# A change to a kernel

A Trainium2 kernel in raw Bass. Each change is traced through the code before it is run; then its result is given, and at the end why.

## The inputs

The reference program's inputs, by name, type and shape:

~~~text
x: float32 [64, 64, 128]
ctx_1024: float32 [64, 64, 128]
g_xattn: float32 [1]
g_ffn: float32 [1]
L0_xattn_ln1_g: float32 [128]
L0_xattn_ln1_b: float32 [128]
L0_xattn_ln2_g: float32 [128]
L0_xattn_ln2_b: float32 [128]
L0_xattn_Wq: float32 [128, 128]
L0_xattn_Wk: float32 [128, 128]
L0_xattn_Wv: float32 [128, 128]
L0_xattn_Wfc: float32 [128, 128]
L0_ffn_Wg: float32 [128, 8]
L0_ffn_Ws1: float32 [128, 256]
L0_ffn_Ws3: float32 [128, 256]
L0_ffn_Ws2: float32 [256, 128]
L0_ffn_We1: float32 [8, 128, 256]
L0_ffn_We3: float32 [8, 128, 256]
L0_ffn_We2: float32 [8, 256, 128]
~~~

## The kernel

This version passes the check below. Parts that the changes do not touch are left out, as marked.

~~~python
from contextlib import ExitStack
import concourse.bass as bass
from concourse import mybir
ALU = mybir.AluOpType
ACT = mybir.ActivationFunctionType
AX_X = mybir.AxisListType.X
F32 = mybir.dt.float32
F32R = mybir.dt.float32r
P = 128
EPS = 1e-5
def gated_attention_and_experts(nc, x, ctx_in, g_xattn, g_ffn, ln1_g, ln1_b, ln2_g, ln2_b,
                                wq, wk, wv, wfc, wg, ws1, ws3, ws2, we1, we3, we2, out, w_dram):
    B, L, D = x.shape
    E, _, F = we1.shape
    HEADS = 16
    HD = D // HEADS
    SCALE = float(HD) ** -0.5
    NT = B * L // P
    HG = HEADS // 2
    CG = HG * HD
    NE = E + 1
    FH = F // P
    CH = 4
    NC = NT // CH
    CT = CH * P
    UP = 2 * F
    WUP = NE * UP
    WALL = WUP + NE * FH * D
    WSL = 2 * P
    SPLITS = WALL // WSL
    WS_FROM = NT - 1 - SPLITS
    HT = NT // 2
    VW = 2 * HD + 2
    NHP = HEADS // 2
    assert B % 2 == 0 and L == 64 and D == P and WALL % WSL == 0 and 0 < WS_FROM < 6 and HT * E == P and NC % 2 == 0
    xt = x.rearrange("(t b) l d -> (b l) t d", b=2)
    ct = ctx_in.rearrange("(t b) l d -> (b l) t d", b=2)
    ot = out.rearrange("(t b) l d -> (b l) t d", b=2)
    with ExitStack() as stack:
        def sb(name, shape, dt=F32):
            return stack.enter_context(nc.sbuf_tensor(name, shape, dt))
        def sem(name):
            return stack.enter_context(nc.semaphore(name))
        x_sb = sb("x_sb", [P, NT, D])
        c_sb = sb("c_sb", [P, NT, D])
        w_raw = sb("w_raw", [P, WALL])
        w_hi = sb("w_hi", [P, WALL], F32R)
        w_lo = sb("w_lo", [P, WALL], F32R)
# ... lines 49 to 58 left out
        gate3 = sb("gate3", [P, 1])
        ident = sb("ident", [P, P])
        head_ab = sb("head_ab", [P, 2, HG])
        head_mask = sb("head_mask", [P, HG])
        stats = sb("stats", [P, 2, 6])
        mv = sb("mv", [P, 2, 2, 2])
        var_eps = sb("var_eps", [P, 2])
        var_x = sb("var_x", [P, 1])
        var_b_eps = sb("var_b_eps", [P, 2])
        rstd_b = sb("rstd_b", [P, 2, 2])
        scale_in = sb("scale_in", [P, 2, 2])
        minus_half = sb("minus_half", [P, 2])
        eps = sb("eps", [P, 2])
        norm = sb("norm", [P, 2, 2, D])
        sT = sb("sT", [P, 2, D])
        tT = sb("tT", [P, 2, D])
        k_st = sb("k_st", [P, 2, 2, L])
        k_mask = sb("k_mask", [P, 2, 2, HG, L])
        qT = sb("qT", [P, 2, P])
        v_mov = sb("v_mov", [P, 2, NHP, 2, VW])
        row_max = sb("row_max", [P, 2, HEADS])
        prob = sb("prob", [P, 2, HEADS, L])
        probT = sb("probT", [P, 2, NHP, P])
        inv_sum = sb("inv_sum", [P, NHP, 2])
        attn = sb("attn", [P, 2, D])
        attnT = sb("attnT", [P, 2, D])
        stats2 = sb("stats2", [P, 6])
        mv2 = sb("mv2", [P, 2, 2])
        xT_f32 = sb("xT_f32", [P, 2, D])
        xn2 = sb("xn2", [P, 2, D])
        order = sb("order", [P, E])
        top1 = sb("top1", [P, NT])
        top2 = sb("top2", [P, NT])
        rank = sb("rank", [P, NT])
        share = sb("share", [P, NT])
        wgt = sb("wgt", [P, NT, E])
        wb = [t[:, 0:CH * E * P].rearrange("p (k e q) -> p k e q", k=CH, e=E)
              for t in (w_raw, c_sb[:, :, :].rearrange("p t d -> p (t d)"))]
        prob_flat = prob[:, :, :, :].rearrange("p b h k -> p (b h k)")
        h = prob_flat[:, 0:FH * CT].rearrange("p (f q) -> p f q", f=FH)
        uw = prob_flat[:, FH * CT:2 * FH * CT].rearrange("p (f q) -> p f q", f=FH)
        yT = k_mask[:, 0, :, :, :].rearrange("p a h k -> p (a h k)")[:, 0:CT]
        h_hi = sb("h_hi", [P, 2, FH, CT], F32R)
        h_lo = sb("h_lo", [P, 2, FH, CT], F32R)
        def routing_place(half, k):
            return c_sb[:, k, :] if half == 0 else probT[:, 0, k, :]
        def by_tile(v):
            return v.rearrange("p (t e) -> p t e", e=E)
        WGT_T = 5
        ps = stack.enter_context(nc.psum_tensor("ps", [P, 8, 512], F32))
        p_in = ps[:, 0, 0:2 * D].rearrange("p (a d) -> p a d", a=2)
        p_x2 = ps[:, 0, 2 * D:3 * D]
        p_x2_late = ps[:, 6, 0:D]
        p_q = ps[:, 1, 0:P]
        p_v = ps[:, 1, 256:256 + 2 * CG].rearrange("p (a h d) -> p a h d", a=2, d=HD)
        p_s = ps[:, 2:4, :].rearrange("p g (h k) -> p (g h) k", k=L)
        p_pT = ps[:, 4:6, :]
        p_o = ps[:, 6, 0:NHP * 2 * VW].rearrange("p (h b v) -> p h b v", h=NHP, b=2)
        p_out = ps[:, 7, 0:D]
        p_k = ps[:, 7, D:D + P]
        p_wT = ps[:, 7, D:D + P]
        p_logit = ps[:, 7, 2 * D:2 * D + NT * E].rearrange("p (t e) -> p t e", e=E)
        x_in = [sem(f"x_in{i}") for i in range(4)]
        c_in = [sem(f"c_in{i}") for i in range(4)]
        w_in = sem("w_in")
        small_in = sem("small_in")
        w_all_in = sem("w_all_in")
        out_done = sem("out_done")
        ident_zero = sem("ident_zero")
        consts_ready = sem("consts_ready")
        mask_step = sem("mask_step")
        mask_ready = sem("mask_ready")
        v_static = sem("v_static")
        gate_ready = sem("gate_ready")
        stats_done = sem("stats_done")
# ... lines 134 to 141 left out
        k_ready = sem("k_ready")
        qv_ready = sem("qv_ready")
        k_out = sem("k_out")
        q_out = sem("q_out")
        v_out = sem("v_out")
        k_masked = sem("k_masked")
        s_ready = sem("s_ready")
        max_done = sem("max_done")
        s_shifted = sem("s_shifted")
        exp_done = sem("exp_done")
        prob_turned = sem("prob_turned")
        probT_done = sem("probT_done")
        o_ready = sem("o_ready")
        inv_done = sem("inv_done")
        attn_ready = sem("attn_ready")
        attn_turned = sem("attn_turned")
        attnT_ready = sem("attnT_ready")
        fc_ready = sem("fc_ready")
        x2_ready = sem("x2_ready")
        stats2_done = sem("stats2_done")
        aggr2_done = sem("aggr2_done")
        xT_f32_ready = sem("xT_f32_ready")
        xn2_ready = sem("xn2_ready")
        xn2_turned = sem("xn2_turned")
        xT_lo_ready = sem("xT_lo_ready")
        w_hi_ready = sem("w_hi_ready")
        w_split = sem("w_split")
        logits_ready = sem("logits_ready")
        gate_exp = sem("gate_exp")
        route = sem("route")
        g_ready = sem("g_ready")
        u_ready = sem("u_ready")
# ... lines 174 to 179 left out
        wgt_turned = sem("wgt_turned")
        wgtT_ready = sem("wgtT_ready")
        wgt_stored = sem("wgt_stored")
        wb_first = sem("wb_first")
# ... lines 184 to 189 left out
        FIRST, LAST = -3, NT + 5
        LOOP_FROM = 6
        LOOP_TO = LOOP_FROM + 2 * ((NT - 3 - LOOP_FROM) // 2)
        def attention_steps(eng, step, first, unit):
            for t in range(FIRST, LOOP_FROM):
                step(t, t % 2)
            with eng.Fori(0, (LOOP_TO - LOOP_FROM) // 2) as j:
                for u in range(2):
                    step(j * 2 + (LOOP_FROM + u), (LOOP_FROM + u) % 2)
            for t in range(LOOP_TO, LAST + 1):
                step(t, t % 2)
                if t == NT:
                    first()
                if NT < t < LAST:
                    unit(0, t - NT - 1, True)
        def within(i):
            return not isinstance(i, int) or 0 <= i < NT
        def reused(i, n=2):
            return not isinstance(i, int) or i >= n
        UNITS = 2 * NE
        EARLY = LAST - NT - 1
        def expert_units(unit, eng):
            for n in range(EARLY, UNITS):
                unit(0, n, True)
            with eng.Fori(1, NC // 2 - 1) as j:
                for n in range(UNITS):
                    unit(j, n, True)
            for n in range(UNITS):
                unit(NC // 2 - 1, n, n < UNITS - 1)
        def chunk_half(n):
            n = n % UNITS
            return n if n < 2 else (n - 2) // E
        def chunk_of(j, n):
            return (j + n // UNITS) * 2 + chunk_half(n)
        def expert_of(n):
            return E if n % UNITS < 2 else (n - 2) % E
        def chunk_before(j, n, slots):
            if n == E + 2 + slots:
                return j * 2
            if n == slots and not (isinstance(j, int) and j == 0):
                return j * 2 - 1
            return None
        def up_bank(f, which):
            return 2 * (1 - f) + which
        def w_up(w, e, which, f):
            at = e * UP + which * F + f * P
            return w[:, at:at + P]
        def w_down(w, e, f):
            at = WUP + (e * FH + f) * D
            return w[:, at:at + D]
        def xT_tile(t, i):
            flat = t[:, :, :].rearrange("p c t -> p (c t)")
            return flat[:, i * P:(i + 1) * P] if isinstance(i, int) else flat[:, bass.ts(i, P)]
        def splits(t):
            return not isinstance(t, int) or WS_FROM <= t < WS_FROM + SPLITS
        def w_slice(t):
            t = t - WS_FROM
            return slice(t * WSL, (t + 1) * WSL) if isinstance(t, int) else bass.ts(t, WSL)
        ROUTE_PARTS = 5
        EXP_STEP = NT - 4
        ROUTE_STEP = NT - 3
        TURN_STEP = NT + 1
        EXP_SLOT = 4
        ROUTE_SLOT = 5
        TURN_SLOT = 11
        def x2_bank(t):
            return p_x2_late if isinstance(t, int) and t > NT else p_x2
        IN_FROM = [0, 4, LOOP_FROM + 2, 20]
        @block.sync
        def _(sp):
            for k, (i0, i1) in enumerate(zip(IN_FROM, IN_FROM[1:] + [NT])):
                sp.dma_start(c_sb[:, i0:i1, :], ct[:, i0:i1, :]).then_inc(c_in[k], 16)
                sp.dma_start(x_sb[:, i0:i1, :], xt[:, i0:i1, :]).then_inc(x_in[k], 16)
                if k == 0:
                    sp.wait_ge(small_in, 16 * 7)
                    sp.wait_ge(w_in, 64)
            up = w_raw[:, 0:WUP].rearrange("p (e w f) -> p e w f", e=NE, w=2)
            down = w_raw[:, WUP:WALL].rearrange("p (e d) -> p e d", e=NE * FH)
            sp.dma_start(up[:, 0:E, 0, :], we1.rearrange("e d f -> d e f")).then_inc(w_all_in, 16)
            sp.dma_start(up[:, 0:E, 1, :], we3.rearrange("e d f -> d e f")).then_inc(w_all_in, 16)
            sp.dma_start(up[:, E, 0, :], ws1).then_inc(w_all_in, 16)
            sp.dma_start(up[:, E, 1, :], ws3).then_inc(w_all_in, 16)
            sp.dma_start(down[:, 0:E * FH, :], we2.rearrange("e (h f) d -> f (e h) d", f=P)).then_inc(w_all_in, 16)
            sp.dma_start(down[:, E * FH:NE * FH, :], ws2.rearrange("(h f) d -> f h d", f=P)).then_inc(w_all_in, 16)
            def store_weights(half):
                sp.wait_ge(wgtT_ready, half + 1)
                rows = w_dram[half * HT:(half + 1) * HT, :, :].rearrange("t e q -> (t e) q")
                sp.dma_start(rows, routing_place(half, WGT_T)).then_inc(wgt_stored, 16)
            store_weights(0)
            sp.wait_ge(w_split, SPLITS)
            for c in range(NC + 2):
                if c < NC:
                    if c == 2:
                        store_weights(1)
                    if c in (0, NC // 2):
                        sp.wait_ge(wgt_stored, 16 if c == 0 else 32)
                    if c >= 2:
                        units = (c // 2 - 1) * UNITS + (E + 2 if c % 2 == 0 else UNITS)
                        sp.wait_ge(uw_done, FH * units)
                    src = w_dram[c * CH:(c + 1) * CH, :, :]
                    if c == 0:
                        some, rest = src[:, 0:2, :], src[:, 2:E, :]
                        sp.dma_start(wb[0][:, :, 0:2, :], some.partition_broadcast(P)).then_inc(wb_first, 16)
                        sp.dma_start(wb[0][:, :, 2:E, :], rest.partition_broadcast(P)).then_inc(wb_in[0], 16)
                    else:
                        sp.dma_start(wb[c % 2], src.partition_broadcast(P)).then_inc(wb_in[c % 2], 16)
                if c >= 2:
                    o = slice((c - 2) * CH, (c - 1) * CH)
                    sp.wait_ge(result_ready, c - 1)
                    sp.dma_start(ot[:, o, :], x_sb[:, o, :]).then_inc(out_done, 16)
            sp.wait_ge(out_done, 16 * NC)
        @block.gpsimd
        def _(pool):
            pool.memset(ident[:, :], 0.0).then_inc(ident_zero, 1)
            pool.memset(head_ab[:, :, :], 1.0).then_inc(mask_step, 1)
            pool.wait_ge(ident_zero, 1)
# ... lines 306 to 308 left out
            pool.affine_select(out=head_ab[:, :, :], in_=head_ab[:, :, :], compare_op=ALU.is_ge, fill=0.0, base=0,
                               pattern=[[-CG, 2], [-HD, HG]], channel_multiplier=1).then_inc(mask_step, 1)
            pool.wait_ge(mask_step, 2)
            pool.affine_select(out=head_ab[:, :, :], in_=head_ab[:, :, :], compare_op=ALU.is_ge, fill=0.0,
                               base=HD - 1, pattern=[[CG, 2], [HD, HG]], channel_multiplier=-1).then_inc(mask_step, 1)
            pool.wait_ge(mask_step, 3)
            pool.tensor_tensor(head_mask[:, :], head_ab[:, 0, :], head_ab[:, 1, :], ALU.add).then_inc(mask_ready, 1)
# ... lines 316 to 322 left out
            SC = 6
            def variance_late(i, b):
                pool.wait_ge(aggr2_done, i + 1)
                pool.tensor_tensor(var_b_eps[:, 1:2], mv2[:, b, 1:2], eps[:, 0:1], ALU.add).then_inc(var2_done, 1)
                pool.wait_ge(var2_done, i + 1)
            def scale_late(i, b):
                pool.wait_ge(xn2_ready, i - 1)
                pool.tensor_tensor(rstd_b[:, b, 1:2], var_b_eps[:, 1:2], minus_half[:, 1:2],
                                   ALU.pow).then_inc(tail_step, 1)
                pool.wait_ge(tail_step, i - (NT - 6) + 1)
            def step(t, b):
# ... lines 334 to 336 left out
                if within(i):
# ... lines 338 to 346 left out
                    pool.wait_ge(scale_step, at + 2)
                    pool.tensor_tensor(var_x[:, :], mv[:, b, 1, 1:2], one, ALU.mult).then_inc(scale_step, 1)
                    pool.wait_ge(scale_step, at + 3)
                    pool.tensor_tensor(var_x[:, :], var_x[:, :], one, ALU.mult).then_inc(scale_step, 1)
                    pool.wait_ge(scale_step, at + 4)
                    pool.tensor_tensor(var_b_eps[:, 0:1], var_x[:, :], eps[:, 0:1], ALU.add).then_inc(scale_step, 1)
                if within(i2) and not (isinstance(t, int) and t > NT):
                    variance_late(i2, b)
                if within(i):
# ... lines 356 to 361 left out
                    pool.wait_ge(scale_step, at + 6)
                    pool.tensor_tensor(one, rstd_b[:, b, 0:1], one, ALU.mult).then_inc(scale_ready, 1)
                    pool.wait_ge(scale_ready, i + 1)
                elif within(i2) and t <= NT:
                    scale_late(i2, b)
                i = t + 1
                if within(i):
# ... lines 369 to 372 left out
                    pool.tensor_tensor(k_mask[:, m, :, :, :],
                                       k_st[:, m, :, :].unsqueeze(2).broadcast_to(shape),
                                       head_mask[:, :].unsqueeze(1).unsqueeze(3).broadcast_to(shape),
                                       ALU.mult).then_inc(k_masked, 1)
                i = t - 5
                if within(i):
# ... lines 379 to 390 left out
            def low(j, n):
                u = j * UNITS + n
                m = n % 2
                for f in range(FH):
                    pool.wait_ge(h_hi_done, u * FH + f + 1)
                    pool.tensor_tensor(h_lo[:, m, f, :], h[:, f, :], h_hi[:, m, f, :].bitcast(F32),
                                       ALU.subtract).then_inc(h_lo_done, 1)
            def unit(j, n, more):
                if more:
                    low(j, n + 1)
# ... lines 401 to 403 left out
        def _(act):
# ... lines 405 to 412 left out
            act.activation(gate[:, :], gate_raw[:, :], ACT.Tanh).then_inc(gate_ready, 1)
            def gate_exponentials(half):
                act.activation(by_tile(routing_place(half, 0)), p_logit[:, half * HT:(half + 1) * HT, :], ACT.Exp,
                               scale=-1.0).then_inc(gate_exp, 1)
            def take_weights(half):
                act.wait_ge(wgt_turned, half + 1)
                act.activation(routing_place(half, WGT_T), p_wT, ACT.Copy).then_inc(wgtT_ready, 1)
            def step(t, b):
                m = 1 - b
                i = t - 1
                if within(i):
                    act.wait_ge(s_shifted, i + 1)
                    act.activation(prob[:, m, :, :], prob[:, m, :, :], ACT.Exp, scale=SCALE).then_inc(exp_done, 1)
                if within(t):
                    if isinstance(t, int) and t == 0:
                        act.wait_ge(v_static, 2)
                    if reused(t):
                        act.wait_ge(o_ready, t - 1)
                    for s in range(2):
                        r = slice(L * s, L * s + L)
                        last = act.activation(v_mov[r, b, :, :, HD * s:HD * s + HD],
                                              p_v[r, :, :, :].rearrange("p a h d -> p h a d"), ACT.Copy)
                    last.then_inc(v_out, 1)
                i = t + 1
                if within(i):
                    act.wait_ge(norm_turned, i + 1)
                    if reused(i):
                        act.wait_ge(qv_ready, i - 1)
                    act.activation(sT[:, m, :], p_in[:, 0, :], ACT.Identity, bias=ln_sb[:, 1:2], scale=ln_sb[:, 0:1])
                    act.activation(tT[:, m, :], p_in[:, 1, :], ACT.Identity, bias=ln_sb[:, 3:4],
                                   scale=ln_sb[:, 2:3]).then_inc(sT_ready, 1)
                if within(t + 1):
                    act.wait_ge(k_ready, t + 2)
                if within(t - 2):
                    act.wait_ge(attn_turned, t - 1)
                if isinstance(t, int) and t == EXP_STEP:
                    gate_exponentials(0)
                if isinstance(t, int) and t == TURN_STEP:
                    take_weights(0)
                i = t + 1
                if within(i):
                    if reused(i):
                        act.wait_ge(k_masked, i - 1)
                    act.activation(k_st[:, m, :, :].rearrange("p s k -> p (s k)"), p_k, ACT.Copy).then_inc(k_out, 1)
                i = t - 2
                if within(i):
                    if reused(i):
                        act.wait_ge(fc_ready, i - 1)
                    act.activation(attnT[:, b, :], p_out, ACT.Copy).then_inc(attnT_ready, 1)
                i = t - 1
                if within(i):
                    for half in range(2):
                        act.wait_ge(prob_turned, i * 2 + half + 1)
                        if reused(i) and half == 0:
                            act.wait_ge(o_ready, i - 1)
                        pairs = slice(half * NHP // 2, (half + 1) * NHP // 2)
                        act.activation(probT[:, m, pairs, :].rearrange("p h q -> p (h q)"), p_pT[:, half, :],
                                       ACT.Copy).then_inc(probT_done, 1)
                i = t + 1
                if within(i):
                    act.wait_ge(qv_ready, i + 1)
                    if reused(i):
                        act.wait_ge(s_ready, i - 1)
                    act.activation(qT[:, m, :], p_q, ACT.Copy).then_inc(q_out, 1)
                i = t - 5
                if within(i):
                    act.wait_ge(xn2_turned, i + 1)
                    act.activation(xT_tile(xT_hi, i), x2_bank(t), ACT.Copy)
                    if reused(i):
                        act.wait_ge(xT_lo_ready, i - 1)
                        act.wait_ge(logits_ready, i - 1)
                    act.activation(xT_f32[:, m, :], x2_bank(t), ACT.Copy).then_inc(xT_f32_ready, 1)
                if splits(t):
                    if isinstance(t, int) and t == WS_FROM:
                        act.wait_ge(w_all_in, 96)
                    s = w_slice(t)
                    act.activation(w_hi[:, s], w_raw[:, s], ACT.Copy).then_inc(w_hi_ready, 1)
            def silu(j, n):
                u = j * UNITS + n
                for f in range(FH):
                    act.wait_ge(g_ready, u * FH + f + 1)
                    act.activation(ps[:, up_bank(f, 0), :], ps[:, up_bank(f, 0), :], ACT.Silu).then_inc(silu_done, 1)
            def high(j, n):
                u = j * UNITS + n
                m = n % 2
                for f in range(FH):
                    act.wait_ge(h_done, u * FH + f + 1)
                    if not (isinstance(j, int) and j == 0 and n < 2):
                        act.wait_ge(y_ready, u - 1)
                    act.activation(h_hi[:, m, f, :], h[:, f, :], ACT.Copy).then_inc(h_hi_done, 1)
            def unit(j, n, more):
                if isinstance(j, int) and (j, n) == (0, 0):
# ... lines 505 to 511 left out
                if isinstance(j, int) and (j, n) == (0, TURN_SLOT):
                    take_weights(1)
                c = chunk_before(j, n, 0)
                if c is not None:
                    take_sums(c, chunk_half(n - 1) if n else 1, j * UNITS + n)
            def take_sums(c, m, units):
                act.wait_ge(y_ready, units)
                if not (isinstance(c, int) and c == 0):
                    act.wait_ge(y_turned, c)
                act.activation(yT, ps[:, 4 + m, :], ACT.Copy).then_inc(yT_ready, 1)
            attention_steps(act, step, lambda: silu(0, 0), unit)
            expert_units(unit, act)
            take_sums(NC - 1, 1, NC * NE)
        @block.vector
        def _(dve):
            dve.memset(v_mov[:, :, :, :, :], 0.0).then_inc(v_static, 1)
            dve.wait_ge(v_static, 1)
            dve.memset(v_mov[0:L, :, :, :, 2 * HD:2 * HD + 1], 1.0)
            dve.memset(v_mov[L:P, :, :, :, 2 * HD + 1:2 * HD + 2], 1.0).then_inc(v_static, 1)
            count = [0]
            def then(instruction):
                count[0] += 1
                instruction.then_inc(route, 1)
                dve.wait_ge(route, count[0])
            full = [P, HT, E]
            def spread(v):
                return v.unsqueeze(2).broadcast_to(full)
            def routing(half, part):
                tiles = slice(half * HT, (half + 1) * HT)
                gt, gt2, pick1, pick2, key = (by_tile(routing_place(half, k)) for k in range(5))
                late = order[:, :].unsqueeze(1).broadcast_to(full)
                def pick(scores, top, picked):
                    then(dve.tensor_tensor(key, scores, spread(top), ALU.is_equal))
                    then(dve.tensor_tensor(key, key, late, ALU.mult))
                    then(dve.tensor_reduce(rank[:, tiles], key, AX_X, ALU.max))
                    then(dve.tensor_tensor(picked, key, spread(rank[:, tiles]), ALU.is_equal))
                if part == 0:
                    if half == 0:
                        then(dve.tensor_scalar(gate3[:, :], gate[:, 1:2], 1.0 / 3.0, None, ALU.mult))
                    dve.wait_ge(gate_exp, half + 1)
                    then(dve.tensor_scalar(gt, gt, 1.0, None, ALU.add))
                    then(dve.reciprocal(gt, gt))
                    then(dve.tensor_reduce(top1[:, tiles], gt, AX_X, ALU.max))
                if part == 1:
                    dve.wait_ge(consts_ready, 2)
                    pick(gt, top1[:, tiles], pick1)
                if part == 2:
                    then(dve.scalar_tensor_tensor(out=gt2, in0=pick1, scalar=-4.0, in1=gt, op0=ALU.mult, op1=ALU.add))
                    then(dve.tensor_reduce(top2[:, tiles], gt2, AX_X, ALU.max))
                    then(dve.tensor_tensor(share[:, tiles], top1[:, tiles], top2[:, tiles], ALU.add))
                    then(dve.reciprocal(share[:, tiles], share[:, tiles]))
                if part == 3:
                    pick(gt2, top2[:, tiles], pick2)
                if part == 4:
                    then(dve.tensor_scalar(share[:, tiles], share[:, tiles], gate3[:, 0:1], None, ALU.mult))
                    then(dve.tensor_tensor(top1[:, tiles], top1[:, tiles], share[:, tiles], ALU.mult))
                    then(dve.tensor_tensor(top2[:, tiles], top2[:, tiles], share[:, tiles], ALU.mult))
                    then(dve.tensor_tensor(pick1, pick1, spread(top1[:, tiles]), ALU.mult))
                    then(dve.tensor_tensor(pick2, pick2, spread(top2[:, tiles]), ALU.mult))
                    dve.tensor_tensor(wgt[:, tiles, :], pick1, pick2, ALU.add).then_inc(wgt_ready, 1)
            def normalise(i, b):
                if within(i):
                    dve.wait_ge(scale_ready, i + 1)
                    if reused(i):
                        dve.wait_ge(norm_turned, i - 1)
                    dve.tensor_scalar(norm[:, b, 0, :], c_sb[:, i, :], mv[:, b, 0, 0:1], scale_in[:, b, 0:1],
                                      ALU.subtract, ALU.mult)
                    dve.tensor_scalar(norm[:, b, 1, :], x_sb[:, i, :], mv[:, b, 1, 0:1], scale_in[:, b, 1:2],
                                      ALU.subtract, ALU.mult).then_inc(norm_ready, 1)
            def step(t, b):
                m = 1 - b
# ... lines 583 to 595 left out
                if within(t):
                    dve.wait_ge(s_ready, t + 1)
                    if reused(t):
                        dve.wait_ge(prob_turned, (t - 1) * 2)
                    dve.tensor_reduce(row_max[:, b, :], p_s, AX_X, ALU.max).then_inc(max_done, 1)
                    dve.wait_ge(max_done, t + 1)
                    if within(i):
                        dve.wait_ge(x2_ready, i + 1)
                        if reused(i, 1):
                            dve.wait_ge(aggr2_done, i)
                    dve.tensor_tensor(prob[:, b, :, :], p_s,
                                      row_max[:, b, :].unsqueeze(2).broadcast_to([P, HEADS, L]),
                                      ALU.subtract).then_inc(s_shifted, 1)
                elif within(i):
# ... lines 610 to 624 left out
                if within(i):
                    if within(t + 2):
                        dve.wait_ge(scale_ready, t + 3)
                    else:
                        dve.wait_ge(tail_step, i - (NT - 6) + 1)
                    if reused(i):
                        dve.wait_ge(xn2_turned, i - 1)
                    dve.tensor_scalar(xn2[:, b, :], x_sb[:, i, :], mv2[:, b, 0:1], rstd_b[:, b, 1:2], ALU.subtract,
                                      ALU.mult).then_inc(xn2_ready, 1)
                i = t - 2
                if within(i):
                    dve.wait_ge(fc_ready, i + 1)
                    if isinstance(i, int) and i == 0:
                        dve.wait_ge(gate_ready, 1)
                    dve.scalar_tensor_tensor(out=x_sb[:, i, :], in0=p_out, scalar=gate[:, 0:1], in1=x_sb[:, i, :],
                                             op0=ALU.mult, op1=ALU.add).then_inc(x2_ready, 1)
                if within(t - 3):
                    dve.wait_ge(stats2_done, t - 2)
                    if reused(t - 3):
                        dve.wait_ge(xn2_ready, t - 4)
                if within(t + 3):
                    dve.wait_ge(stats_done, t + 4)
                i = t - 1
                if within(i):
                    dve.wait_ge(o_ready, i + 1)
                    for s in range(2):
                        r = slice(L * s, L * s + L)
                        last = dve.reciprocal(inv_sum[r, :, :], p_o[r, :, s, 2 * HD:VW])
                    last.then_inc(inv_done, 1)
                if within(t - 3):
                    dve.bn_aggr(mv2[:, m, :], stats2[:, :]).then_inc(aggr2_done, 1)
                if within(t + 3):
                    dve.bn_aggr(mv[:, m, 0, :], stats[:, 0, :])
                    dve.bn_aggr(mv[:, m, 1, :], stats[:, 1, :]).then_inc(aggr_done, 1)
                if within(i):
                    dve.wait_ge(inv_done, i + 1)
                    if reused(i):
                        dve.wait_ge(attn_turned, i - 1)
                    for s in range(2):
                        r = slice(L * s, L * s + L)
                        last = dve.tensor_tensor(
                            attn[r, m, :].rearrange("p (h s d) -> p h s d", s=2, d=HD),
                            p_o[r, :, s, 0:2 * HD].rearrange("p h (s d) -> p h s d", s=2),
                            inv_sum[r, :, :].unsqueeze(3).broadcast_to([L, NHP, 2, HD]), ALU.mult)
                    last.then_inc(attn_ready, 1)
            def hidden(j, n):
                u = j * UNITS + n
                e = expert_of(n)
                m = chunk_half(n)
                first = isinstance(j, int) and j == 0
                for f in range(FH):
                    dve.wait_ge(u_ready, u * FH + f + 1)
                    if e == 0 and f == 0:
                        if first and not m:
                            dve.wait_ge(wb_first, 16)
                        elif not m:
                            dve.wait_ge(wb_in[0], (j + 1) * 16)
                        else:
                            dve.wait_ge(wb_in[1], (j + 1) * 16)
                    if e == 2 and f == 0 and first and not m:
                        dve.wait_ge(wb_in[0], 16)
                    if not (first and n == 0):
                        dve.wait_ge(h_done, (u - 1) * FH + f + 1)
                    if e == E:
                        dve.tensor_scalar(uw[:, f, :], ps[:, up_bank(f, 1), :], gate3[:, 0:1], None,
                                          ALU.mult).then_inc(uw_done, 1)
                    else:
                        dve.tensor_tensor(uw[:, f, :].rearrange("p (k q) -> p k q", k=CH),
                                          ps[:, up_bank(f, 1), :].rearrange("p (k q) -> p k q", k=CH),
                                          wb[m][:, :, e, :], ALU.mult).then_inc(uw_done, 1)
                for f in range(FH):
                    dve.wait_ge(silu_done, u * FH + f + 1)
                    dve.wait_ge(uw_done, u * FH + f + 1)
                    if not (first and n == 0):
                        dve.wait_ge(h_lo_done, (u - 1) * FH + f + 1)
                    dve.tensor_tensor(h[:, f, :], ps[:, up_bank(f, 0), :], uw[:, f, :], ALU.mult).then_inc(h_done, 1)
            def add_sums(c):
                o = slice(c * CH, (c + 1) * CH) if isinstance(c, int) else bass.ts(c, CH)
                dve.wait_ge(y_turned, c + 1)
                dve.tensor_tensor(x_sb[:, o, :], ps[:, 6, :].rearrange("p (k d) -> p k d", k=CH), x_sb[:, o, :],
                                  ALU.add).then_inc(result_ready, 1)
            def unit(j, n, more):
                if more:
                    hidden(j, n + 1)
                if isinstance(j, int) and j == 0 and 0 <= n - ROUTE_SLOT < ROUTE_PARTS:
                    routing(1, n - ROUTE_SLOT)
                c = chunk_before(j, n, 1)
                if c is not None:
                    add_sums(c)
# ... lines 714 to 717 left out
        def _(pe):
            pe.wait_ge(consts_ready, 1)
            pe.wait_ge(w_in, 64)
            def turn_weights(half):
                pe.wait_ge(wgt_ready, half + 1)
                flat = wgt[:, half * HT:(half + 1) * HT, :].rearrange("p t e -> p (t e)")
                pe.transpose(p_wT, flat, ident[:, :]).then_inc(wgt_turned, 1)
            def step(t, b):
                m = 1 - b
# ... lines 727 to 732 left out
                if within(t):
                    pe.wait_ge(q_out, t + 1)
                    pe.wait_ge(k_masked, t + 1)
                    if reused(t, 1):
                        pe.wait_ge(s_shifted, t)
                if within(i):
                    if within(t - 6):
                        pe.wait_ge(xT_f32_ready, t - 5)
                    if reused(i, 1):
                        pe.wait_ge(sT_ready, i)
                    pe.wait_ge(norm_ready, i + 1)
                    pe.transpose(p_in[:, 0, :], norm[:, m, 0, :], ident[:, :])
                    pe.transpose(p_in[:, 1, :], norm[:, m, 1, :], ident[:, :]).then_inc(norm_turned, 1)
                if within(t):
                    for g in range(2):
                        for s in range(2):
                            c = slice(CG * g, CG * g + CG)
                            o = slice(L * s, L * s + L)
                            last = pe.matmul(ps[o, 2 + g, :], qT[c, b, o],
                                             k_mask[c, b, s, :, :].rearrange("p h k -> p (h k)"), start=True, stop=True)
                    last.then_inc(s_ready, 1)
                if within(t - 3) or within(t - 6):
                    pe.wait_ge(x2_ready, min(t - 2, NT) if isinstance(t, int) else t - 2)
                i = t - 6
                if within(i):
                    pe.wait_ge(xT_f32_ready, i + 1)
                    pe.matmul(p_logit[:, i, :], xT_f32[:, b, :], wg_raw[:, :], start=True,
                              stop=True).then_inc(logits_ready, 1)
                i = t + 1
                if within(i):
                    pe.wait_ge(sT_ready, i + 1)
                    if reused(i, 1):
                        pe.wait_ge(k_out, i)
                    pe.matmul(p_k, wk_sb[:, :], sT[:, m, :], start=True, stop=True).then_inc(k_ready, 1)
                if isinstance(t, int) and t == TURN_STEP:
                    turn_weights(0)
                i = t - 2
                if within(i):
                    pe.wait_ge(attn_ready, i + 1)
                    pe.transpose(p_out, attn[:, b, :], ident[:, :]).then_inc(attn_turned, 1)
                i = t - 1
                if within(i):
                    pe.wait_ge(exp_done, i + 1)
                    flat = prob[:, m, :, :].rearrange("p h k -> p (h k)")
                    for half in range(2):
                        if reused(i, 1):
                            pe.wait_ge(probT_done, i * 2 - 1 + half)
                        for hp in range(half * NHP // 2, (half + 1) * NHP // 2):
                            last = pe.transpose(ps[:, 4 + half, (hp % 4) * P:(hp % 4 + 1) * P],
                                                flat[:, hp * P:(hp + 1) * P], ident[:, :])
                        last.then_inc(prob_turned, 1)
                i = t + 1
                if within(i):
                    if reused(i, 1):
                        pe.wait_ge(v_out, i)
                    pe.matmul(p_q, wq_sb[:, :], tT[:, m, :], start=True, stop=True)
                    for s in range(2):
                        for o in range(2):
                            last = pe.matmul(p_v[L * o:L * o + L, s, :, :], sT[:, m, L * s:L * s + L],
                                             wv_sb[:, :].rearrange("p (h o d) -> p o h d", o=2, d=HD)[:, o, :, :],
                                             start=True, stop=True)
                    last.then_inc(qv_ready, 1)
                i = t - 2
                if within(i):
                    pe.wait_ge(attnT_ready, i + 1)
                    if within(t + 1):
                        pe.wait_ge(k_out, t + 2)
                    pe.matmul(p_out, attnT[:, b, :], wfc_sb[:, :], start=True, stop=True).then_inc(fc_ready, 1)
                i = t - 5
                if within(i):
                    pe.wait_ge(xn2_ready, i + 1)
                    if not within(t + 1) and reused(i, 1):
                        pe.wait_ge(xT_f32_ready, i)
                    if isinstance(t, int) and t == NT + 1:
                        pe.wait_ge(attn_ready, NT)
                    pe.transpose(x2_bank(t), xn2[:, m, :], ident[:, :]).then_inc(xn2_turned, 1)
                i = t - 1
                if within(i):
                    pe.wait_ge(v_out, i + 1)
                    pe.wait_ge(probT_done, i * 2 + 2)
                    if reused(i, 1):
                        pe.wait_ge(attn_ready, i)
                    for hp in range(NHP):
                        last = pe.matmul(p_o[:, hp, :, :].rearrange("p b v -> p (b v)"), probT[:, m, hp, :],
                                         v_mov[:, m, hp, :, :].rearrange("p b v -> p (b v)"), start=True, stop=True)
                    last.then_inc(o_ready, 1)
            def up_half(j, n, f):
                u = j * UNITS + n
                c = chunk_of(j, n)
                e = expert_of(n)
                for which, done, free in ((1, u_ready, uw_done), (0, g_ready, h_done)):
                    if not (isinstance(j, int) and (j, n) == (0, 0)):
                        pe.wait_ge(free, (u - 1) * FH + f + 1)
                    o = ps[:, up_bank(f, which), :]
                    pe.matmul(o, w_up(w_hi, e, which, f), xT_hi[:, c, :], start=True, stop=False)
                    pe.matmul(o, w_up(w_hi, e, which, f), xT_lo[:, c, :], start=False, stop=False)
                    pe.matmul(o, w_up(w_lo, e, which, f), xT_hi[:, c, :], start=False, stop=True).then_inc(done, 1)
            def up(j, n):
                for f in range(FH):
                    up_half(j, n, f)
            def down(j, n):
# ... lines 834 to 837 left out
                for f in range(FH):
                    pe.wait_ge(h_lo_done, u * FH + f + 1)
                    if f == 0 and e == E and not first:
                        pe.wait_ge(yT_ready, chunk_of(j, n) - 1)
                    o = ps[:, 4 + chunk_half(n), :]
                    head = e == E and f == 0
                    tail = e == E - 1 and f == FH - 1
                    hi = h_hi[:, m, f, :]
                    pe.matmul(o, w_down(w_hi, e, f), hi, start=head, stop=False)
                    pe.matmul(o, w_down(w_lo, e, f), hi, start=False, stop=False)
                    last = pe.matmul(o, w_down(w_hi, e, f), h_lo[:, m, f, :], start=False, stop=tail)
                last.then_inc(y_ready, 1)
            def first():
                pe.wait_ge(xT_f32_ready, NT - 4)
                up_half(0, 0, 1)
            def unit(j, n, more):
                if more:
                    up(j, n + 1)
                down(j, n)
                if isinstance(j, int) and (j, n) == (0, TURN_SLOT):
                    pe.wait_ge(gate_exp, 2)
                    turn_weights(1)
                c = chunk_before(j, n, 1)
                if c is not None:
                    turn_sums(c)
            def turn_sums(c):
                pe.wait_ge(yT_ready, c + 1)
                if not (isinstance(c, int) and c == 0):
                    pe.wait_ge(result_ready, c)
                for k in range(CH):
                    last = pe.transpose(ps[:, 6, k * P:(k + 1) * P], yT[:, k * P:(k + 1) * P], ident[:, :])
                last.then_inc(y_turned, 1)
            attention_steps(pe, step, first, unit)
            pe.wait_ge(xT_lo_ready, NT)
            expert_units(unit, pe)
            turn_sums(NC - 1)
_INS = ['x', 'ctx_1024', 'g_xattn', 'g_ffn', 'L0_xattn_ln1_g', 'L0_xattn_ln1_b', 'L0_xattn_ln2_g', 'L0_xattn_ln2_b',
        'L0_xattn_Wq', 'L0_xattn_Wk', 'L0_xattn_Wv', 'L0_xattn_Wfc', 'L0_ffn_Wg', 'L0_ffn_Ws1', 'L0_ffn_Ws3',
        'L0_ffn_Ws2', 'L0_ffn_We1', 'L0_ffn_We3', 'L0_ffn_We2']
_OUTS = [((64, 64, 128), 'float32')]
def kernel(**inputs):
# ... lines 879 to 884 left out
    for name in _INS:
        a = _np.ascontiguousarray(inputs[name])
        arrays[f"in_{name}_dram"] = a
        args.append(nc.dram_tensor(f"in_{name}_dram", a.shape, _mybir.dt.from_np(a.dtype), kind="ExternalInput").ap())
    for i, (shape, dtype) in enumerate(_OUTS):
        dt = _mybir.dt.from_np(_np.dtype(dtype))
        args.append(nc.dram_tensor(f"out_{i}_dram", shape, dt, kind="ExternalOutput").ap())
    args.append(nc.dram_tensor("routing_weights", (32, 8, 128), _mybir.dt.float32).ap())
# ... lines 893 to 897 left out
~~~

## The check

Each version is built for the chip and then run in the instruction-level simulator with its race detector on. The run must end, and the outputs must be finite and agree with the reference within bounds. A version can fail by a data race, a semaphore race, a deadlock, NaN or inf, wrong values, a read of memory that it has not written, or a refusal by the build. The simulator fills memory that was never written with NaN and refuses most reads of bytes that still belong to an earlier tile. The race detector takes semaphore waits and drains, with what follows from them, as order. Queue order serves between TensorE's matmuls and transposes, except in the row-tile case below; on another engine it does not order a compute instruction's write after an earlier compute instruction's read, whatever the distance. It also counts as data races, when nothing orders them, two engines on one PSUM bank and 32-partition quadrant, reads included; two matmuls from different row tiles of one tiling mode into one bank and quadrant; and two Pool instructions in which different Q7 cores both read or both write the same 16 partitions, the cores being counted from each operand's start partition. A wait on an engine's compute instruction covers its earlier compute instructions. Most reads of SBUF or PSUM bytes last written under another tensor's name are refused, padding included.

## Change 1, to the kernel above

~~~diff
--- before.py
+++ after.py
@@ -30,7 +30,8 @@
     SPLITS = WALL // WSL
     WS_FROM = NT - 1 - SPLITS
     HT = NT // 2
-    VW = 2 * HD + 2
+    QW = 4 * HD
+    QT = D // QW
     NHP = HEADS // 2
     assert B % 2 == 0 and L == 64 and D == P and WALL % WSL == 0 and 0 < WS_FROM < 6 and HT * E == P and NC % 2 == 0
     xt = x.rearrange("(t b) l d -> (b l) t d", b=2)
@@ -75,12 +76,12 @@
         k_st = sb("k_st", [P, 2, 2, L])
         k_mask = sb("k_mask", [P, 2, 2, HG, L])
         qT = sb("qT", [P, 2, P])
-        v_mov = sb("v_mov", [P, 2, NHP, 2, VW])
+        v_st = sb("v_st", [P, 2, 2, QT, 3, 2 * HD])
+        head_ones = sb("head_ones", [P, 3, 2 * HD])
         row_max = sb("row_max", [P, 2, HEADS])
         prob = sb("prob", [P, 2, HEADS, L])
         probT = sb("probT", [P, 2, NHP, P])
-        inv_sum = sb("inv_sum", [P, NHP, 2])
-        attn = sb("attn", [P, 2, D])
+        inv_sum = sb("inv_sum", [P, P])
         attnT = sb("attnT", [P, 2, D])
         stats2 = sb("stats2", [P, 6])
         mv2 = sb("mv2", [P, 2, 2])
@@ -113,7 +114,8 @@
         p_v = ps[:, 1, 256:256 + 2 * CG].rearrange("p (a h d) -> p a h d", a=2, d=HD)
         p_s = ps[:, 2:4, :].rearrange("p g (h k) -> p (g h) k", k=L)
         p_pT = ps[:, 4:6, :]
-        p_o = ps[:, 6, 0:NHP * 2 * VW].rearrange("p (h b v) -> p h b v", h=NHP, b=2)
+        p_oT = ps[:, 6, 0:P]
+        p_sumT = ps[:, 4, 0:P]
         p_out = ps[:, 7, 0:D]
         p_k = ps[:, 7, D:D + P]
         p_wT = ps[:, 7, D:D + P]
@@ -154,8 +156,7 @@
         o_ready = sem("o_ready")
         inv_done = sem("inv_done")
         attn_ready = sem("attn_ready")
-        attn_turned = sem("attn_turned")
-        attnT_ready = sem("attnT_ready")
+        sums_ready = sem("sums_ready")
         fc_ready = sem("fc_ready")
         x2_ready = sem("x2_ready")
         stats2_done = sem("stats2_done")
@@ -430,8 +431,8 @@
                         act.wait_ge(o_ready, t - 1)
                     for s in range(2):
                         r = slice(L * s, L * s + L)
-                        last = act.activation(v_mov[r, b, :, :, HD * s:HD * s + HD],
-                                              p_v[r, :, :, :].rearrange("p a h d -> p h a d"), ACT.Copy)
+                        last = act.activation(v_st[r, b, :, :, 0:3:2, HD * s:HD * s + HD].rearrange("p a j u d -> p (a j) u d"),
+                                              p_v[r, :, :, :].rearrange("p a (j u) d -> p (a j) u d", u=2), ACT.Copy)
                     last.then_inc(v_out, 1)
                 i = t + 1
                 if within(i):
@@ -443,8 +444,6 @@
                                    scale=ln_sb[:, 2:3]).then_inc(sT_ready, 1)
                 if within(t + 1):
                     act.wait_ge(k_ready, t + 2)
-                if within(t - 2):
-                    act.wait_ge(attn_turned, t - 1)
                 if isinstance(t, int) and t == EXP_STEP:
                     gate_exponentials(0)
                 if isinstance(t, int) and t == TURN_STEP:
@@ -454,11 +453,6 @@
                     if reused(i):
                         act.wait_ge(k_masked, i - 1)
                     act.activation(k_st[:, m, :, :].rearrange("p s k -> p (s k)"), p_k, ACT.Copy).then_inc(k_out, 1)
-                i = t - 2
-                if within(i):
-                    if reused(i):
-                        act.wait_ge(fc_ready, i - 1)
-                    act.activation(attnT[:, b, :], p_out, ACT.Copy).then_inc(attnT_ready, 1)
                 i = t - 1
                 if within(i):
                     for half in range(2):
@@ -524,10 +518,12 @@
             take_sums(NC - 1, 1, NC * NE)
         @block.vector
         def _(dve):
-            dve.memset(v_mov[:, :, :, :, :], 0.0).then_inc(v_static, 1)
+            dve.memset(v_st[:, :, :, :, :, :], 0.0)
+            dve.memset(head_ones[:, :, :], 0.0).then_inc(v_static, 1)
             dve.wait_ge(v_static, 1)
-            dve.memset(v_mov[0:L, :, :, :, 2 * HD:2 * HD + 1], 1.0)
-            dve.memset(v_mov[L:P, :, :, :, 2 * HD + 1:2 * HD + 2], 1.0).then_inc(v_static, 1)
+            for s in range(2):
+                last = dve.memset(head_ones[L * s:L * s + L, 0:3:2, HD * s:HD * s + HD], 1.0)
+            last.then_inc(v_static, 1)
             count = [0]
             def then(instruction):
                 count[0] += 1
@@ -646,11 +642,8 @@
                     dve.wait_ge(stats_done, t + 4)
                 i = t - 1
                 if within(i):
-                    dve.wait_ge(o_ready, i + 1)
-                    for s in range(2):
-                        r = slice(L * s, L * s + L)
-                        last = dve.reciprocal(inv_sum[r, :, :], p_o[r, :, s, 2 * HD:VW])
-                    last.then_inc(inv_done, 1)
+                    dve.wait_ge(sums_ready, i + 1)
+                    dve.reciprocal(inv_sum[:, :], p_sumT).then_inc(inv_done, 1)
                 if within(t - 3):
                     dve.bn_aggr(mv2[:, m, :], stats2[:, :]).then_inc(aggr2_done, 1)
                 if within(t + 3):
@@ -658,15 +651,10 @@
                     dve.bn_aggr(mv[:, m, 1, :], stats[:, 1, :]).then_inc(aggr_done, 1)
                 if within(i):
                     dve.wait_ge(inv_done, i + 1)
+                    dve.wait_ge(o_ready, i + 1)
                     if reused(i):
-                        dve.wait_ge(attn_turned, i - 1)
-                    for s in range(2):
-                        r = slice(L * s, L * s + L)
-                        last = dve.tensor_tensor(
-                            attn[r, m, :].rearrange("p (h s d) -> p h s d", s=2, d=HD),
-                            p_o[r, :, s, 0:2 * HD].rearrange("p h (s d) -> p h s d", s=2),
-                            inv_sum[r, :, :].unsqueeze(3).broadcast_to([L, NHP, 2, HD]), ALU.mult)
-                    last.then_inc(attn_ready, 1)
+                        dve.wait_ge(fc_ready, i - 1)
+                    dve.tensor_tensor(attnT[:, m, :], p_oT, inv_sum[:, :], ALU.mult).then_inc(attn_ready, 1)
             def hidden(j, n):
                 u = j * UNITS + n
                 e = expert_of(n)
@@ -766,10 +754,6 @@
                     pe.matmul(p_k, wk_sb[:, :], sT[:, m, :], start=True, stop=True).then_inc(k_ready, 1)
                 if isinstance(t, int) and t == TURN_STEP:
                     turn_weights(0)
-                i = t - 2
-                if within(i):
-                    pe.wait_ge(attn_ready, i + 1)
-                    pe.transpose(p_out, attn[:, b, :], ident[:, :]).then_inc(attn_turned, 1)
                 i = t - 1
                 if within(i):
                     pe.wait_ge(exp_done, i + 1)
@@ -777,6 +761,8 @@
                     for half in range(2):
                         if reused(i, 1):
                             pe.wait_ge(probT_done, i * 2 - 1 + half)
+                            if half == 0:
+                                pe.wait_ge(inv_done, i)
                         for hp in range(half * NHP // 2, (half + 1) * NHP // 2):
                             last = pe.transpose(ps[:, 4 + half, (hp % 4) * P:(hp % 4 + 1) * P],
                                                 flat[:, hp * P:(hp + 1) * P], ident[:, :])
@@ -794,7 +780,9 @@
                     last.then_inc(qv_ready, 1)
                 i = t - 2
                 if within(i):
-                    pe.wait_ge(attnT_ready, i + 1)
+                    pe.wait_ge(attn_ready, i + 1)
+                    if isinstance(t, int) and t == TURN_STEP:
+                        pe.wait_ge(wgtT_ready, 1)
                     if within(t + 1):
                         pe.wait_ge(k_out, t + 2)
                     pe.matmul(p_out, attnT[:, b, :], wfc_sb[:, :], start=True, stop=True).then_inc(fc_ready, 1)
@@ -812,9 +800,19 @@
                     pe.wait_ge(probT_done, i * 2 + 2)
                     if reused(i, 1):
                         pe.wait_ge(attn_ready, i)
-                    for hp in range(NHP):
-                        last = pe.matmul(p_o[:, hp, :, :].rearrange("p b v -> p (b v)"), probT[:, m, hp, :],
-                                         v_mov[:, m, hp, :, :].rearrange("p b v -> p (b v)"), start=True, stop=True)
+                    for u in range(2):
+                        for j in range(QT):
+                            last = pe.matmul(p_sumT[QW * j:QW * j + QW, :],
+                                             head_ones[:, u:u + 2, :].rearrange("p k d -> p (k d)"),
+                                             probT[:, m, 2 * j + u, :], start=u == 0, stop=u == 1)
+                    last.then_inc(sums_ready, 1)
+                    for a in range(2):
+                        q = slice(L * a, L * a + L)
+                        for u in range(2):
+                            for j in range(QT):
+                                last = pe.matmul(p_oT[QW * j:QW * j + QW, q],
+                                                 v_st[:, m, a, j, u:u + 2, :].rearrange("p k d -> p (k d)"),
+                                                 probT[:, m, 2 * j + u, q], start=u == 0, stop=u == 1)
                     last.then_inc(o_ready, 1)
             def up_half(j, n, f):
                 u = j * UNITS + n
~~~

### Trace

1. The hunks in order.
- Constants: `VW` goes; `QW = 4 * HD` = 32 and `QT` = 4 come.
- SBUF: `v_mov` and `attn` go; `v_st` [P,2,2,4,3,16] and `head_ones` [P,3,16] come; `inv_sum` becomes [P,P]. Net growth is a few hundred bytes per partition.
- PSUM: `p_oT` is bank 6 columns 0:128; `p_sumT` is bank 4 columns 0:128, shared with `p_pT` half 0.
- Semaphores: `attn_turned` and `attnT_ready` go; `sums_ready` comes.
- ScalarE: the V copy writes `v_st`; the `attn_turned` wait and the `attnT` copy go.
- VectorE: new memsets; one reciprocal after `sums_ready`; one product into `attnT` after `o_ready` and `fc_ready`.
- TensorE: the transpose of `attn` goes; `inv_done` guards bank 4; fc waits `attn_ready`, and `wgtT_ready` at step 33; sums and outputs are built in 32-column tiles.

2. Sizes: D=128, HD=8, HEADS=16, NT=32, NHP=8. SPLITS = 27F/256 with 0 < WS_FROM < 6, and F=256 gives SPLITS 27, WS_FROM 4 and FH 2.

3. Does the new arithmetic give the old attention? `p_v` partition is 64·o + key, where o is the head within a pair; its `a` is the batch row and its `h` the pair 2j+u. ScalarE puts it in slot 2u, columns 8·o to 8·o+8, on rows of half o. For u=0 the slots 0:2 are [V,0]; for u=1 the slots 1:3 are [0,V]. Output row is 32j+16u+8o+d = 8·head+d, the feature order that `wfc_sb` takes. `probT[:, m, 2j+u, q]` holds the pair's keys by query, and q is the half for batch `a`. `head_ones` has ones in the same pattern, so `p_sumT` repeats each head's sum over its 8 rows. The product is already transposed. Values agree.

4. Are the operands legal? The output view `0:3:2` has strides a=192, j=48, so (a j) merges to 8 steps of 48; then u 2 steps of 32, d 8. On the input side a=64 and j=16 merge likewise. Three free dims on both sides. The stationary operand is 32 contiguous columns, and outputs start at partitions 0, 32, 64, 96, which the Trainium skill's TensorE page names as column tile positions. The VectorE product has one PSUM input. Whether the builder has a narrower limit at 96 is not shown.

5. Do `start` flags wipe partial sums? The zero region is bank × quadrant (the Trainium skill's PSUM page). For `p_sumT`, each quadrant j receives start at u=0, then accumulates at u=1; other j are other quadrants. For `p_oT`, a=0 finishes u=0,1 in each quadrant before a=1 starts; that start clears bits, not data, and nothing adds to columns 0:64 again. All stationary operands of the sums and output matmuls span 128 rows, so no two row tiles of theirs meet in one bank. Sound.

6. First reads. `v_st` and `head_ones` are zeroed, `v_static` reaches 1, ones are written, it reaches 2. ScalarE at t=0 has `act.wait_ge(v_static, 2)` before its first V copy, and TensorE waits `v_out` before the sums, so it sees `head_ones` too. The zero middle slot and off-diagonal columns are never rewritten.

7. Bank 4, trip i=0: transposes, ScalarE's copy (`probT_done` 1 and 2), then `pe.wait_ge(probT_done, i * 2 + 2)`, then the sums, then VectorE reads after `sums_ready` 1. Trip i=1: TensorE waits `probT_done` 1 and `inv_done` 1 before transposing into bank 4; ScalarE reads only after `prob_turned`, hence after the reciprocal. A middle trip i=16 waits 31 and 16, alike. Last trip i=31 at t=32: no transpose follows. The next writer is `down(0,0)` at t=33, which waits `h_lo_done`; that follows `h_hi_done` and VectorE's `h_done`, issued after VectorE's step 32. Ordered.

8. Bank 6: TensorE waits `attn_ready` i before sums and output, so tile i-1's read is over. At t=33 `x2_bank` moves here and `pe.wait_ge(attn_ready, NT)` precedes it. Closed.

9. Is `inv_sum`, a single buffer, overwritten while the previous product reads it? VectorE queue order does not serve. The reciprocal now waits `sums_ready`, not `o_ready`. But `pe.wait_ge(attn_ready, i)` stands above the sums matmuls, so `sums_ready` i+1 implies the earlier product. Reading it back, `inv_done` i+1 is waited on.

10. `attnT` is written at parity m in step t (i=t-1) and read at parity b a step later: the same slot. Reuse waits `fc_ready` i-1, tile i-2. For i=2 that is 1. The fc matmul waits `attn_ready` i+1. `v_st` and `probT` reuse wait `o_ready`, which comes after both matmul sets.

11. Bank 7 after the removed waits. In a middle step t=15, TensorE waits `x2_ready` 13, writes logits 9, then `p_k` of tile 16. ScalarE reads it after `k_ready` 17 and raises `k_out` 17. TensorE's next bank 7 write is fc, behind `k_out` 17 and `attn_ready` 14; VectorE reads `p_out` after `fc_ready`. The following logits wait `x2_ready`.
At t=28, `gate_exponentials(0)` comes after `k_ready` 30 and before the copy that raises `k_out` 30, and fc waits 30, so the read is covered.
At t=33 there is no `k_out` wait. The weights' transpose raises `wgt_turned`, ScalarE reads and raises `wgtT_ready` 1, and the new wait stands before fc. At t=34 logits wait `x2_ready` 32.

12. Other uses of the removed or moved waits. VectorE's `o_ready` wait stood before `bn_aggr` into `mv`, whose slot `normalise` read. `sums_ready` stands in the same place and follows TensorE's `norm_ready` wait, so that order stays. ScalarE at t=31 to 33 loses `attn_turned`, but its copies there wait `prob_turned`, `o_ready` or `xn2_turned`.

13. Deadlock? TensorE at step t needs `inv_done` t-1 and `attn_ready` t-1 from VectorE's step t-1, which needs `sums_ready` and `o_ready` from TensorE's step t-1. VectorE in step t waits `fc_ready` t-1 before `sums_ready`, and fc precedes sums on TensorE. At t=33 ScalarE reaches `take_weights(0)` after `silu(0,0)`, which needs TensorE's `first` at t=32, then `wgt_turned`, which precedes fc. No cycle in printed lines. Parts of VectorE's `step` and TensorE's `step` and `down` are left out; whether an unseen line uses a removed name cannot be told.

14. Semaphores: `sums_ready` is raised by TensorE only, once per tile, and reaches 32.

15. No fault found. The riskiest access is `p_sumT` inside the transposes' bank, closed by `pe.wait_ge(inv_done, i)`; next comes `inv_sum` reuse, closed by the `attn_ready` wait above the sums. The forecast is a pass, with the left-out lines and the builder's treatment of 32-column tiles as the remaining doubt.

Verdict before the run: it passes the check (chance of passing: 88 in 100).

### Result

The version passed the check. It also gave the right result on a Trainium2 chip.

## Why change 1 passed

A near version failed with a data race:

~~~text
PsumBankConflict: PSUM bank conflict (core 0): PE WRITE(ps) and the earlier Activation READ(ps) both use PSUM bank 7, partitions 0-31, and nothing orders them: the earlier instruction is Activation instruction #387 and engine PE is only synchronized with Activation instructions through #384.
Prior Instruction I-1278 : ACT Activation wait:S[wgt_turned]>=1 out=[dt.float32@c_sb_set+640:[[4096, 128], [1, 128]]] in=[dt.float32@ps_set+3712:[[4096, 128], [1, 128]], 0, 1, 0] func=ActivationFunctionType.Copy  update:S[wgtT_ready]++1
[cut]
~~~

From that version to this one:

~~~diff
--- before.py
+++ after.py
@@ -782,4 +782,6 @@
                 if within(i):
                     pe.wait_ge(attn_ready, i + 1)
+                    if isinstance(t, int) and t == TURN_STEP:
+                        pe.wait_ge(wgtT_ready, 1)
                     if within(t + 1):
                         pe.wait_ge(k_out, t + 2)
~~~

The easiest place to break was bank 7 at `TURN_STEP`. There `pe.transpose(p_wT, ...)` raises `wgt_turned`, ScalarE reads `p_wT` in `take_weights(0)`, and TensorE then writes `p_out` with the fc matmul; both views lie in bank 7. Before the change, fc waited `attnT_ready`. ScalarE raised it after `take_weights(0)`, and a wait on an engine's compute instruction covers its earlier compute instructions.

The change lets VectorE's product write `attnT` itself and drops ScalarE's copy, so fc waits `attn_ready`, which says nothing about ScalarE's read. The `k_out` wait is skipped because `within(t + 1)` is false at t=33. `pe.wait_ge(wgtT_ready, 1)` supplies the order.

The near version lacks that wait. Its message names the ScalarE copy waiting `wgt_turned>=1` at `ps_set+3712` (7·512+128, the start of `p_wT`) and finds TensorE synchronized only through #384, short of #387. The write is not named; it is likely the fc matmul of tile 31. The deciding rule is in the check and the message. The Trainium skill's PSUM page states it for the chip too: two engines must not access one bank and quadrant at once.

In bank 4, also shared, `pe.wait_ge(inv_done, i)` keeps the next transposes behind VectorE's read of `p_sumT`.

The trace in hindsight. The forecast was right. Step 11 decided it: no `k_out` wait at t=33, so `wgtT_ready` must stand before fc. Step 12 is false in saying that ScalarE's copies at t=31 to 33 "wait `prob_turned`, `o_ready` or `xn2_turned`": the copy in `take_weights(0)` at t=33 waits only `wgt_turned`. Step 13 is incomplete: `silu(0, 0)` waits `g_ready` 1 and 2, while `first` makes only `up_half(0, 0, 1)`; the other half must come from left-out lines. Step 7's order through `down(0,0)` also rests partly on left-out lines. The pass settles the doubts about the 32-column tiles at partition 96 and about unseen uses of removed names; the chip run gave the right result.

To carry over. When a copy moves to another engine, list what else the removed semaphore ordered on the old engine, including its earlier reads of the same PSUM bank, and check the steps where a conditional wait such as `k_out` is skipped.
